# A change to a kernel

A Trainium2 kernel in raw Bass. Each change is traced through the code before it is run; then its result is given, and at the end why.

## The inputs

From the reference program:

~~~python
kernel_name = 'mk_gps_d2_gnn_r16_e8e491'
~~~

The reference program's inputs, by name, type and shape:

~~~text
x: float32 [625, 512]
src: int32 [10000]
dst: int32 [10000]
edge_type_2: int32 [10000]
L0_gnn_basis1: float32 [30, 512, 512]
L0_gnn_att1: float32 [2, 30]
L0_gnn_gate_w1: float32 [2, 512, 1]
L0_gnn_root1: float32 [512, 512]
L0_gnn_bias1: float32 [512]
L0_gnn_basis2: float32 [30, 512, 512]
L0_gnn_att2: float32 [2, 30]
L0_gnn_gate_w2: float32 [2, 512, 1]
L0_gnn_root2: float32 [512, 512]
L0_gnn_bias2: float32 [512]
L0_mix_kqv_w: float32 [512, 1536]
L0_mix_kqv_b: float32 [1536]
L0_mix_proj_w: float32 [512, 512]
L0_mix_proj_b: float32 [512]
L0_mix_n1_g: float32 [512]
L0_mix_n1_b: float32 [512]
L0_mix_n2_g: float32 [512]
L0_mix_n2_b: float32 [512]
L0_mix_mlp_w1: float32 [512, 512]
L0_mix_mlp_b1: float32 [512]
L0_mix_mlp_w2: float32 [512, 512]
L0_mix_mlp_b2: float32 [512]
L0_mix_w: float32 [256, 512]
L0_ffn_router_w: float32 [64, 512]
L0_ffn_w1: float32 [128, 512]
L0_ffn_b1: float32 [128]
L0_ffn_w2: float32 [512, 128]
L0_ffn_b2: float32 [512]
L1_gnn_norm1_g: float32 [512]
L1_gnn_norm1_b: float32 [512]
L1_gnn_norm2_g: float32 [512]
L1_gnn_norm2_b: float32 [512]
L1_gnn_W_conv: float32 [512, 512]
L1_gnn_b_conv: float32 [512]
L1_gnn_Wq: float32 [512, 512]
L1_gnn_Wk: float32 [512, 512]
L1_gnn_Wv: float32 [512, 512]
L1_gnn_Wo: float32 [512, 512]
L1_gnn_proj: float32 [256, 64]
L1_mix_w_qkv: float32 [1536, 512]
L1_mix_w_proj: float32 [512, 512]
L1_mix_b_proj: float32 [512]
L1_ffn_Wg: float32 [512, 8]
L1_ffn_bg: float32 [8]
L1_ffn_W1: float32 [8, 512, 2048]
L1_ffn_b1: float32 [8, 2048]
L1_ffn_W2: float32 [8, 2048, 512]
L1_ffn_b2: float32 [8, 512]
~~~

## The kernel

This version passes the check below. Parts that the changes do not touch are left out, as marked.

~~~python
import concourse.bass as bass
from concourse import mybir
from contextlib import ExitStack
N = 625
H = 512
NE = 10000
P = 125
TT = N // P
KT = H // 128
ET = NE // P
EU = 4
EG = ET // EU
# ... lines 13 to 17 left out
E1, F1 = 8, 2048
HEADS, DH = 8, 64
NA = 128
HALF = ((0, 312), (312, 313))
Y0 = 8
ROW = TT * H
COLW = 626
# ... lines 25 to 34 left out
PSUM_ORDER = [("rng", 1), ("A0", 8), ("hTa", 4), ("A2", 4), ("hTb", 1), ("xnTa", 3), ("A3", 4), ("xnTb", 2), ("A", 4),
              ("kq", 16), ("v", 5), ("wk", 3), ("xdk", 1), ("wq", 3),
              ("ks", 1), ("kptvA", 1), ("xdq", 1), ("kptvB", 1), ("qpT", 5), ("D", 1), ("pv", 2), ("proj", 5),
              ("h2Ta", 2), ("gate1", 1), ("h2Tb", 3), ("m1", 8),
              ("m2", 5), ("Z1", 16), ("h1T", 8), ("gate2", 1), ("h1r", 5), ("Z2b", 3), ("o2", 5),
              ("xfT", 5), ("rt", 1), ("hf", 2), ("pos", 1), ("fy", 5),
# ... lines 41 to 47 stand in the diff
def sum_order(layer):
    order = [(b, r) for b in range(NB - LAST * layer) for r in range(2)]
    return order + [(b, r) for r in range(2) for b in range(NB - LAST * layer, NB)]
SUM_AT = {(layer, b, r): 2 * NB * layer + i + 1 for layer in range(2) for i, (b, r) in enumerate(sum_order(layer))}
USE_OF = {}
for _n, (_layer, _b, _place) in enumerate(BASES):
    USE_OF[_layer, _b] = sum(at == _place for _, _, at in BASES[:_n]) + 1
A_BLOCK = [("A0", 0), ("A0", 4), ("A2", 0), ("A3", 0), ("A", 0)]
ROW_PARTS = ((0, 112), (112, 13))
TURNS = {"o2": (0, 1, 2, 4, 6), "xfT": (3, 5, 7, 8, 9)}
# ... lines 58 to 63 stand in the diff
for _n, _c in PSUM_ORDER:
    TILE0[_n] = _at
    _at += _c
ACT_READS = [("A0", 8), ("hTa", 4), ("A2", 4), ("hTb", 1), ("xnTa", 3), ("A3", 4), ("xnTb", 2), ("A", 4), ("kq", 16), ("v", 5), ("xdk", 1), ("wk", 5), ("ks", 1), ("kptvA", 1), ("xdq", 1), ("wq", 5),
             ("kptvB", 1), ("qpT", 5), ("pv", 2), ("h2Ta", 2), ("gate1", 1), ("h2Tb", 3), ("m1", 8), ("m2", 5),
             ("Z1", 16), ("h1T", 8), ("gate2", 1), ("h1r", 5), ("Z2", 16), ("xfT", 5), ("hf", 2),
             ("xn2a", 2), ("aq", 1), ("xn2b", 3), ("ak", 1), ("av", 1), ("ad", 1), ("uk", 8), ("xbw", 5), ("anT", 7), ("uq", 8), ("conv", 8), ("kv", 3),
             ("qfT", 4), ("xv", 5), ("atT", 1), ("ha", 1), ("xo", 8), ("xeT", 5), ("combT", 2)]
# ... lines 72 to 75 left out
def gps_two_layers(nc, I, out):
# ... lines 77 to 79 left out
    with ctx:
# ... lines 81 to 83 left out
        def S(name):
            if name not in sems:
                sems[name] = ctx.enter_context(nc.semaphore(name))
            return sems[name]
# ... lines 88 to 113 left out
        el_i = sb("el_i", [1, 16], i32)
        b2_split, ones_r = sb("b2_split", [33, H], f32r), sb("ones_r", [33, P], f32r)
        with ExitStack() as before:
# ... lines 117 to 121 left out
            weights = sb_before("weights", [128, 20736])
# ... lines 123 to 126 left out
        xe_hi, xe_lo = half[3], half[4]
        hid_hi, hid_lo = (sb(name, [128, 4, COLW], f32r) for name in ("hid_hi", "hid_lo"))
        sb("_rest_of_AT", [128, 2 * TT * N - 8 * COLW])
        sb("_raw_chunks", [128, 4096])
        ew_hi, ew_lo = (sb(name, [128, 4, 2048], f32r) for name in ("ew_hi", "ew_lo"))
# ... lines 132 to 136 left out
        def wmat(at, k=KT, n=H):
            return weights[:, at:at + k * n].rearrange("p (k n) -> p k n", k=k)
        z2_hi, z2_lo = (half[2], half[3]), (half[5], half[6])
        w2_hi = [t.rearrange("p (k n) -> p k n", k=KT) for t in (ew_hi[:, 1, :], ew_hi[:, 0, :])]
        w2_lo = [ew_hi[:, 2 + r, :].rearrange("p (k n) -> p k n", k=KT) for r in range(2)]
# ... lines 142 to 148 left out
        def rowvec(name, parts=P):
            return slot[7][0:parts, ROWS[name] * H:(ROWS[name] + 1) * H]
        def colvec(name, k):
            return cols[:, COL_AT[name] + k:COL_AT[name] + k + 1]
        x, xn, xnT = row(0), row(1), col(2)
        wrel = [[wmat(4096 + 2048 * (2 * l + r)) for r in range(2)] for l in range(2)]
        kqv_w = wmat(12288, KT, 3 * H)
        proj_w, mlp_w1, mlp_w2 = wmat(12288), wmat(14336), wmat(16384)
# ... lines 157 to 163 stand in the diff
        oh = slot[6][0:P, 0:438 * (EU + 1)].bitcast(f16)
        oh2 = slot[5][0:P, 0:438 * EU].bitcast(f16)
        oh_src = [[ring[:, 876 * u:876 * u + N] for u in range(EU)] for ring in (oh, oh2)]
        oh_dst = [[ring[:, 876 * u + 626:876 * u + 876] for u in range(EU)] for ring in (oh, oh2)]
# ... lines 168 to 171 left out
        dstf, relf = small[0:P, 480:560], small[0:P, 560:640]
        pres, gez = (tmp[0:P, i, 0:TT * ET // 2].bitcast(f16).rearrange("p (j t) -> p j t", j=TT) for i in range(2))
        rank2, held2 = (tmp[0:1, i, 256:256 + 2 * TT * EG].rearrange("p (i j q) -> p i j q", i=2, j=TT) for i in range(2))
        rg = small[0:1, 640:960]
# ... lines 176 to 182 stand in the diff
        conv_hi, conv_lo = (ew_lo[:, b, :].rearrange("p (k n) -> p k n", k=KT) for b in (1, 2))
        Z_AT = (5, 6)
        GATED = ((3, 4), (3, 1))
        h1 = col(4)
        def lin(t, name):
            return t[:, LIN[name], :].rearrange("p (k n) -> p k n", k=KT)
        def wait_split(eng, it, c, part=1):
            if c == 1:
                eng.wait_ge(S("ew_split1"), it + 1)
            else:
                eng.wait_ge(S("ew_split"), 14 * it + (2 * max(c - 1, 0) + part + 1))
        def raw1(c):
# ... lines 195 to 204 stand in the diff
        combT = half[6][0:72, 2, :]
        eb2_split = half[6][0:72, 3, 0:H]
        aqT = slot[1][:, 0:512].rearrange("p (k t) -> p k t", k=KT)
        akT = slot[1][:, 512:1024].rearrange("p (k t) -> p k t", k=KT)
# ... lines 209 to 214 left out
        xbw, xk_row, xv_row, xq, res = row(6), row(6), row(3), col(4), col(5)
# ... lines 216 to 227 left out
        hid = col(5)
        comb = small[0:P, 128:128 + TT * E1].rearrange("p (j e) -> p j e", j=TT)
# ... lines 230 to 236 left out
        HEAD_ORDER = [0, 2, 1, 3, 4, 6, 5, 7]
        def ub(stage, h):
            at = HEAD_ORDER.index(h)
            return B(stage, at // 2)[:, M * (at % 2):M * (at % 2) + M]
# ... lines 241 to 246 left out
        def B(stage, n=0):
            return bank[(TILE0[stage] + n) % 8]
        freed = {}
        for name, count in PSUM_ORDER:
            for n in range(count):
# ... lines 252 to 257 stand in the diff
        for n in range(3):
            freed[TILE0["wk"] + n] = ("wk", min(2 * n + 2, TT))
            freed[TILE0["wq"] + n] = ("wq", min(2 * n + 2, TT))
        for n in range(8):
            freed[TILE0["xo"] + n] = ("xo_low", n + 1)
            freed[TILE0["xpr"] + XP_TILE[n]] = ("xp", n + 1)
        for j in range(TT):
            freed[TILE0["xpr"] + X3_TILE[j]] = ("x3r", j + 1)
# ... lines 266 to 272 stand in the diff
                name, value = freed[g - 8]
                if name in READ0:
                    pe.wait_ge(S("act_read"), READ0[name] + value)
                else:
                    pe.wait_ge(S(name if name.endswith("_low") else name + "_out"), value)
            return B(stage, n)
        block = ctx.enter_context(nc.Block())
        @block.sync
        def _(sp):
            def load(dst, src, name):
                sp.dma_start(dst, src).then_inc(S(name), 16)
            x_rows = I["x"].rearrange("(j p) n -> p j n", p=P)
            for a, n in ROW_PARTS:
                load(edges[a:a + n, :, :], I["edges"][a:a + n, :, :], "edges_in")
            for a, n in ROW_PARTS:
                load(x[a:a + n, :, :], x_rows[a:a + n, :, :], "x_in")
            sp.wait_ge(S("x_in"), 32)
            load(kqv_w, I["L0_mix_kqv_w"].rearrange("(k p) n -> p k n", p=128), "kqv_in")
            load(prm_w, I["prm_wT"].rearrange("(k p) n -> p k n", p=128), "prm_in")
            load(gate_w[:, :, :, :], I["gate_w"], "gate_in")
            load(att[:, :, :, :], I["att"].partition_broadcast(128), "att_in")
            for name in ROWS:
                load(rowvec(name, 128), I["row_" + name].partition_broadcast(128), "rows_in")
            for i, name in enumerate(BIAS_ROWS):
                load(slot[7][64 * i:64 * i + 64, 0:H], I["row_" + name].partition_broadcast(64), "bias4_in")
            bases = [I[f"L0_gnn_basis{layer + 1}"].rearrange("b (k p) n -> b p k n", p=128) for layer in range(2)]
            user = {}
            for layer, b, at in BASES:
                if at in user:
                    sp.wait_ge(S("w_sum"), SUM_AT[user[at][0], user[at][1], 1])
                elif at == 18432:
                    sp.wait_ge(S("psum_full"), filled("wq", 3))
                elif at == 14336:
                    sp.wait_ge(S("psum_full"), filled("m1", 8))
                elif at == 16384:
                    sp.wait_ge(S("psum_full"), filled("m2", 5))
                user[at] = (layer, b)
                load(wmat(at), bases[layer][b], basis_sem(at))
            sp.wait_ge(S("w_sum"), SUM_AT[user[18432][0], user[18432][1], 1])
            load(ffn_rt, I["router_wT"].rearrange("(k p) n -> p k n", p=128), "ffn_in")
            load(ffn_w1, I["ffn_w1T"].rearrange("(k p) n -> p k n", p=128), "ffn_in")
            load(ffn_w2, I["ffn_w2T"], "ffn_in")
            sp.wait_ge(S("w_sum"), 4 * NB)
            load(W_conv, I["L1_gnn_W_conv"].rearrange("(k p) n -> p k n", p=128), "Wconv_in")
            load(Wq, I["L1_gnn_Wq"].rearrange("(k p) n -> p k n", p=128), "Wqkvo_in")
            sp.wait_ge(S("psum_full"), filled("o2", 5))
            load(Wk, I["L1_gnn_Wk"].rearrange("(k p) n -> p k n", p=128), "Wqkvo_in")
            load(Wv, I["L1_gnn_Wv"].rearrange("(k p) n -> p k n", p=128), "Wqkvo_in")
            load(Wo, I["L1_gnn_Wo"].rearrange("(k p) n -> p k n", p=128), "Wqkvo_in")
            load(projT[0:64, :], I["projT"], "projT_in")
            load(projT[64:128, :], I["projT"], "projT_in")
            load(small[0:P, 0:E1], I["L1_ffn_bg"].partition_broadcast(P), "Wg_in")
            load(eb1[:, :], I["eb1"], "eb_in")
            sp.wait_ge(S("psum_full"), filled("fy", 5))
            load(Wg, I["L1_ffn_Wg"].rearrange("(k p) n -> p k n", p=128), "Wg_in")
            sp.wait_ge(S("psum_full"), filled("ak", 1))
            sp.wait_ge(S("conv_split"), 1)
            w_lin = [I["w_projT"] if name == "proj" else I["w_qkvT"][:, H * QKV[name]:H * QKV[name] + H] for name in LIN_ORDER]
            for i in range(4):
                if i >= 2:
                    sp.wait_ge(S("lin_split"), i - 1)
# ... lines 334 to 352 stand in the diff
                e = sp.value_load(el_i[0:1, bass.ds(it + 1, 1)], min_val=0, max_val=E1 - 1)
                for c in range(8):
                    wait_split(sp, it + 1 if c >= 2 else it, (c + 6) % 8)
                    load_chunk(e, c)
            for j in range(TT):
                sp.wait_ge(S("x4"), TT * n_act + (j + 1))
                for a, n in ROW_PARTS:
                    sp.dma_start(out[P * j + a:P * j + a + n, :], x[a:a + n, j, :]).then_inc(S("stored"), 16)
            sp.wait_ge(S("stored"), 32 * TT)
        @block.gpsimd
        def _(pool):
# ... lines 364 to 427 left out
            pool.tensor_tensor(conv_lo, W_conv, conv_hi.bitcast(f32), ALU.subtract).then_inc(S("conv_split"), 1)
# ... lines 429 to 432 left out
            def split_linear(i, used):
                hi, lo = (t[:, LIN[LIN_ORDER[i]], :] for t in (ew_hi, ew_lo))
                raw = weights[:, 2048 * (i % 2):2048 * (i % 2) + 2048]
# ... lines 436 to 438 left out
                pool.tensor_tensor(lo, raw, hi.bitcast(f32), ALU.subtract).then_inc(S("lin_split"), 1)
            pool.wait_ge(S("kmax"), 1)
            pool.partition_all_reduce(amax_kr, amax_k, 128, bass.bass_isa.ReduceOp.max).then_inc(S("kmax_all"), 1)
# ... lines 442 to 447 left out
            link(pool.memset(xe_hi[:, :, N:COLW].bitcast(f32), 0.0))
            pool.memset(xe_lo[:, :, N:COLW].bitcast(f32), 0.0).then_inc(S("pads"), 1)
            pool.memset(eb2_split.bitcast(f32), 0.0).then_inc(S("pads"), 1)
            pool.wait_ge(S("eb2_high"), 2)
            pool.tensor_tensor(eb2_split[64:64 + E1, :], eb2, eb2_split[0:E1, :].bitcast(f32), ALU.subtract).then_inc(S("eb2_low"), 1)
# ... lines 453 to 455 left out
            for j in range(TT):
                pool.wait_ge(S("xe_col"), j + 1)
                pool.wait_ge(S("act_read"), READ0["xeT"] + j + 1)
                pool.tensor_tensor(xe_lo[:, :, P * j:P * j + P], col(2)[:, :, P * j:P * j + P],
# ... lines 460 to 472 stand in the diff
                act.dma_start(dst, src).then_inc(S(name), 16)
            step = [0]
            def link(ins):
                step[0] += 1
                ins.then_inc(S("act_step"), 1)
                act.wait_ge(S("act_step"), step[0])
            def sqrt_for(n, e):
                act.wait_ge(S("ln_var"), n + 1)
                act.activation(sd[:, :] if e == 2 else sd[0:P, :], mv[0:P, :, 1:2].rearrange("p j o -> p (j o)"), ACT.Sqrt,
                               bias=eps[0:P, e:e + 1]).then_inc(S("ln_std"), 1)
            def sqrt_of_tile(name, e, j):
                act.wait_ge(S(name + "_var"), j + 1)
                act.activation(sd[0:P, j:j + 1], mv[0:P, j, 1:2], ACT.Sqrt, bias=eps[0:P, e:e + 1]).then_inc(S(name + "_std"), 1)
# ... lines 486 to 488 left out
            def copy_out(stage, n, dst, src, func=ACT.Copy, **kw):
                act.wait_ge(S("psum_full"), filled(stage, n + 1))
                act.activation(dst, src, func, **kw).then_inc(S("act_read"), 1)
            load(cols[:, :], I["cols"], "cols_in")
            act.wait_ge(S("consts"), 1)
            act.wait_ge(S("x_in"), 32)
            for j in range(TT):
                ins = act.activation(xn[:, j, :], x[:, j, :], ACT.Copy, accum_out=x_sum[:, j:j + 1])
            link(ins)
            link(act.activation(x_mean, x_sum, ACT.Copy, scale=-1.0 / H))
# ... lines 499 to 501 left out
            act.activation(sd[0:P, :], x_sum, ACT.Sqrt, bias=eps[0:P, 0:1], scale=1.0 / H).then_inc(S("x_std"), 1)
            act.wait_ge(S("h_var"), 1)
            act.activation(sd[0:P, :], hv, ACT.Sqrt, bias=eps[0:P, 1:2], scale=1.0 / H).then_inc(S("h_std"), 1)
            for j in range(TT):
                act.activation(xn[:, j, :], x[:, j, :], ACT.Identity, scale=rs[0:P, j:j + 1], bias=nmr[:, j:j + 1]).then_inc(S("xn_row"), 1)
            act.wait_ge(S("h_rs"), 1)
            for j in range(TT):
                act.wait_ge(S("xn_row"), j + 1)
                act.activation(row(3)[:, j, :], xn[:, j, :], ACT.Copy, scale=hv[:, j:j + 1]).then_inc(S("h_row"), 1)
# ... lines 511 to 544 left out
            act.activation(bias4[:, :], slot[7][:, 0:H], ACT.Copy).then_inc(S("bias4_high"), 1)
# ... lines 546 to 548 left out
            def exps(w, xd, dst, xdv):
                copy_out(xd, 0, xdv, B(xd)[0:P, 0:TT])
                act.wait_ge(S("act_read"), READ0[xd] + 1)
                for j in range(TT):
                    act.wait_ge(S("psum_full"), filled(w, j // 2 + 1))
                    act.activation(dst[:, j, :], B(w, j // 2)[0:P, M * (j % 2):M * (j % 2) + M], ACT.Exp,
                                   bias=xdv[:, j:j + 1]).then_inc(S("act_read"), 1)
# ... lines 556 to 594 left out
            for r in range(2):
                if r:
                    act.wait_ge(S("x_y"), 80)
                for j in range(TT):
                    act.activation(row(3 + r)[:, j, :], xn[:, j, :], ACT.Copy, scale=gates[:, 0, j, r:r + 1]).then_inc(S("xg1"), 1)
# ... lines 600 to 602 left out
            for l, Z in enumerate(("Z1", "Z2")):
                if l == 1:
# ... lines 605 to 611 left out
                    for j in range(TT):
                        act.wait_ge(S("psum_full"), filled("h1r", j + 1))
                        act.activation(row(GATED[1][0])[:, j, :], B("h1r", j)[0:P, :], ACT.Copy, scale=gates[:, 1, j, 0:1]).then_inc(S("xg2"), 1)
                        copy_out("h1r", j, row(GATED[1][1])[:, j, :], B("h1r", j)[0:P, :], ACT.Copy, scale=gates[:, 1, j, 1:2])
                for n in range(16):
# ... lines 617 to 619 left out
                    else:
                        Z2_filled(act, n)
                        act.activation(col(Z_AT[r])[:, m, a:a + w], Z2_bank(n)[:, 0:w], ACT.Copy).then_inc(S("act_read"), 1)
                    if l == 1 and n % 8 == 7:
                        act.wait_ge(S("act_read"), READ0["Z2"] + n + 1)
                        act.activation(z2_hi[r][:, :, 0:N], col(Z_AT[r])[:, :, 0:N], ACT.Copy).then_inc(S("o2_high"), 1)
                    if l == 1 and n in (11, 13):
                        act.wait_ge(S("w_sum"), SUM_AT[1, NB - 1, (n - 11) // 2])
                        act.activation(w2_hi[(n - 11) // 2], wrel[1][(n - 11) // 2], ACT.Copy).then_inc(S("o2_high"), 1)
# ... lines 629 to 655 left out
            act.activation(sd[:, 0:KT], mv[:, 0:KT, 1:2].rearrange("p j o -> p (j o)"), ACT.Sqrt, bias=eps[:, 0:1]).then_inc(S("bn_std"), 1)
            for k in range(KT):
                act.wait_ge(S("bn1"), k + 1)
                act.activation(xb_hi[:, k, 0:N], col(3)[:, k, 0:N], ACT.Copy).then_inc(S("xb_high"), 1)
# ... lines 660 to 662 left out
            for h in HEAD_ORDER:
                act.activation(ke[:, h, :], ub("uk", h), ACT.Exp, bias=abias_k[:, h:h + 1]).then_inc(S("act_read"), 1)
# ... lines 665 to 669 left out
            for h in HEAD_ORDER:
                act.activation(qe[:, h, :], ub("uq", h), ACT.Exp, bias=abias_q[:, h:h + 1]).then_inc(S("act_read"), 1)
# ... lines 672 to 690 left out
            for n in range(8):
                m, (a, w) = by_half(n)
                copy_out("xo", n, hid_hi[:, m, a:a + w], B("xo", n)[:, 0:w])
            act.wait_ge(S("bn_var"), 2)
            act.activation(sd[:, 0:KT], mv[:, 0:KT, 1:2].rearrange("p j o -> p (j o)"), ACT.Sqrt, bias=eps[:, 0:1]).then_inc(S("bn_std"), 1)
            act.wait_ge(S("eb_in"), 32)
            act.wait_ge(S("pads"), 2)
            act.activation(eb2_split[0:E1, :], eb2, ACT.Copy).then_inc(S("eb2_high"), 1)
            act.activation(eb2_split[32:32 + E1, :], eb2, ACT.Copy).then_inc(S("eb2_high"), 1)
            for j in range(TT + 1):
                if j < TT:
                    sqrt_of_tile("xe_row", 0, j)
                if j:
                    tile = B("xeT", j - 1)[:, 0:KT * P].rearrange("p (k t) -> p k t", k=KT)
                    act.wait_ge(S("psum_full"), filled("xeT", j))
                    act.activation(col(2)[:, :, P * j - P:P * j], tile, ACT.Copy).then_inc(S("xe_col"), 1)
                    copy_out("xeT", j - 1, xe_hi[:, :, P * j - P:P * j], tile)
# ... lines 708 to 726 stand in the diff
                act.wait_ge(S("eh_out"), 32 * it + 1)
# ... lines 728 to 740 stand in the diff
        def _(dve):
            step = [0]
            def link(ins):
                step[0] += 1
# ... lines 745 to 747 left out
            def layernorm(src, dst, name, wait=None):
                for j in range(TT):
                    if wait:
                        dve.wait_ge(S(wait), j + 1)
# ... lines 752 to 759 left out
                for j in range(TT):
                    dve.tensor_scalar(dst[:, j, :], src[:, j, :], mv[0:P, j, 0:1], rs[0:P, j:j + 1],
                                      ALU.subtract, ALU.mult).then_inc(S(name), 1)
            def layernorm_by_tile(src, dst, name, make, at_once=False):
                def normalise(j):
                    dve.wait_ge(S(name + "_std"), j + 1)
                    link(dve.reciprocal(rs[0:P, j:j + 1], sd[0:P, j:j + 1]))
                    dve.tensor_scalar(dst[:, j, :], src[:, j, :], mv[0:P, j, 0:1], rs[0:P, j:j + 1], ALU.subtract, ALU.mult)\
# ... lines 768 to 813 left out
            dve.tensor_tensor(pres[:, 0:TT - 1, :], gez[:, 0:TT - 1, :], gez[:, 1:TT, :], ALU.subtract).then_inc(S("presence"), 1)
# ... lines 815 to 853 left out
            def sum_bases(layer, first, last):
                for b, r in sum_order(layer)[first:last]:
                    at = place[layer, b]
                    dve.wait_ge(S(basis_sem(at)), 16 * USE_OF[layer, b])
# ... lines 858 to 873 left out
            dve.tensor_tensor(b2_split[32:33, :], rowvec("ffn_b2", 128)[32:33, :], b2_split[32:33, :].bitcast(f32),
                              ALU.subtract).then_inc(S("b2_split"), 1)
# ... lines 876 to 888 left out
            def y_row(j):
                dve.wait_ge(S(f"proj_bias{j}"), 16)
                dve.wait_ge(S("psum_full"), filled("proj", j + 1))
                dve.scalar_tensor_tensor(row(4)[:, j, :], B("proj", j)[0:P, :], rD[:, j:j + 1], row(3)[:, j, :],
                                         ALU.mult, ALU.add).then_inc(S("proj_out"), 1)
# ... lines 894 to 899 left out
            for i, r in ((1, 0), (2, 0), (3, 1), (4, 1)):
                dve.wait_ge(S("o2_high"), i)
                if i in (1, 4):
                    dve.tensor_tensor(z2_lo[r][:, :, 0:N], col(Z_AT[r])[:, :, 0:N], z2_hi[r][:, :, 0:N].bitcast(f32),
                                      ALU.subtract).then_inc(S("o2_low"), 1)
                else:
                    dve.tensor_tensor(w2_lo[r], wrel[1][r], w2_hi[r].bitcast(f32), ALU.subtract).then_inc(S("o2_low"), 1)
# ... lines 907 to 941 left out
            dve.tensor_tensor(T[1], T[0], mx8[:, :, 0:1].to_broadcast([P, TT, E0]), ALU.subtract).then_inc(S("gap"), 1)
# ... lines 943 to 964 left out
            def lower_half(k):
                dve.wait_ge(S("xb_high"), k + 1)
                dve.tensor_tensor(xb_lo[:, k, 0:N], col(3)[:, k, 0:N], xb_hi[:, k, 0:N].bitcast(f32), ALU.subtract).then_inc(S("xb_low"), 1)
# ... lines 968 to 976 left out
            dve.scalar_tensor_tensor(abias_k, adiag[:, 8:16], -1.0, amax_kr, ALU.mult, ALU.subtract).then_inc(S("phi_bias"), 1)
# ... lines 978 to 984 left out
            dve.scalar_tensor_tensor(abias_q, adiag[:, 0:8], -1.0, amax_q, ALU.mult, ALU.subtract).then_inc(S("phi_bias"), 1)
# ... lines 986 to 991 left out
            dve.tensor_tensor(hid_lo[:, :, 0:N], col(2)[:, :, 0:N], hid_hi[:, :, 0:N].bitcast(f32), ALU.subtract).then_inc(S("xn2_split"), 1)
# ... lines 993 to 999 left out
            def phi_min(n):
                dve.wait_ge(S("psum_full"), filled("xk", n + 1) if n < TT else filled("xq", n - TT + 1))
# ... lines 1002 to 1019 left out
            for n in range(2):
                dve.wait_ge(S("psum_full"), filled("at", n + 1))
# ... lines 1022 to 1043 left out
            for n in range(8):
                m, (a, w) = by_half(n)
                dve.wait_ge(S("act_read"), READ0["xo"] + n + 1)
                dve.tensor_tensor(hid_lo[:, m, a:a + w], B("xo", n)[:, 0:w], hid_hi[:, m, a:a + w].bitcast(f32),
                                  ALU.subtract).then_inc(S("xo_low"), 1)
# ... lines 1049 to 1065 left out
            U = [table(6, i, E1) for i in range(6)]
            dve.wait_ge(S("psum_full"), filled("el", 1))
            dve.wait_ge(S("Wg_in"), 32)
            dve.tensor_tensor(U[0], B("el")[0:P, 0:TT * E1].rearrange("p (j e) -> p j e", j=TT),
                              small[0:P, 0:E1].unsqueeze(1).to_broadcast([P, TT, E1]), ALU.add).then_inc(S("el_out"), 1)
            dve.wait_ge(S("el_out"), 1)
            largest(U[0])
            link(dve.tensor_tensor(U[1], U[0], mx8[:, :, 1:2].to_broadcast([P, TT, E1]), ALU.is_ge))
            sel = U[5].rearrange("p j e -> p (j e)")[:, 0:E1]
            dve.tensor_reduce(sel, U[1].rearrange("p j e -> p e j"), AX.X, ALU.add).then_inc(S("selected"), 1)
            dve.tensor_tensor(eexp, top2, top1, ALU.subtract).then_inc(S("gap"), 1)
            for i, (name, first) in enumerate((("y_mm", Y0), ("eh_out", 1), ("hid_split", 1))):
                dve.memset(small[0:1, 1015 + i:1016 + i], 0.0).then_inc(S(name), first)
            dve.wait_ge(S("psum_full"), filled("en", 1))
            key1, srt = small[0:1, 808:816], small[0:1, 816:824]
            dve.scalar_tensor_tensor(key1, B("en")[0:1, 0:E1], 0.5, rev, ALU.is_ge, ALU.mult).then_inc(S("en_out"), 1)
# ... lines 1082 to 1084 left out
            link(dve.tensor_scalar(key1, key1, float(E1), None, ALU.add))
            dve.tensor_copy(el_i[0:1, 0:8], key1).then_inc(S("elist"), 1)
            dve.wait_ge(S("elist"), 1)
            link(dve.tensor_scalar(srt, srt, 0.5, None, ALU.is_ge))
# ... lines 1089 to 1094 stand in the diff
            link(dve.tensor_tensor(b2, s1, eexp, ALU.mult))
            dve.tensor_tensor(U[2], U[2], bc(s1, E1), ALU.mult)
            link(dve.tensor_tensor(U[3], U[3], bc(b2, E1), ALU.mult))
            link(dve.tensor_tensor(comb, U[2], U[3], ALU.add))
            dve.wait_ge(S("pads"), 3)
            high, low, again = (comb72[:, :, 32 * i:32 * i + E1] for i in range(3))
            dve.tensor_copy(again, comb)
            link(dve.tensor_copy(high, comb))
            dve.tensor_tensor(low, comb, high.bitcast(f32), ALU.subtract).then_inc(S("comb"), 1)
            for j in range(TT):
                dve.wait_ge(S("psum_full"), filled("eb2", j + 1))
# ... lines 1106 to 1122 stand in the diff
                        dve.wait_ge(S("y_last"), (TT - 1) * it + j + 1)
                    else:
# ... lines 1125 to 1130 stand in the diff
                for i, (a, b) in enumerate(pairs):
                    ins = pe.matmul(out, a, b, start=i == 0, stop=i == len(pairs) - 1)
                return ins
            def tile_to_cols(stage, n, j, src, ready):
# ... lines 1135 to 1139 left out
            def cols_out(stage, w, at, act_in, tiles=KT, n0=0, k_in=KT):
                for m in range(tiles):
                    for hf, (a, wd) in enumerate(HALF):
                        n = n0 + 2 * m + hf
                        bk = claim(pe, stage, n)
                        group(bk[:, 0:wd], [(w[:, k, at + 128 * m:at + 128 * m + 128], act_in[:, k, a:a + wd])
                                            for k in range(k_in)]).then_inc(S("psum_full"), 1)
            def rows_out(stage, act_in, w, at=0, k_in=KT, width=H):
                for j in range(TT):
                    bk = claim(pe, stage, j)
                    group(bk[0:P, 0:width], [(act_in[:, k, P * j:P * j + P], w[:, k, at:at + width])
                                             for k in range(k_in)]).then_inc(S("psum_full"), 1)
            def split_cols(out, wh, wl, th, tl, m, a):
                w = 314 if a else 312
                return group(out[:, 0:w], [(wt[:, k, 128 * m:128 * m + 128], t[:, k, a:a + w]) for k in range(KT)
                                           for wt, t in ((wh, th), (wh, tl), (wl, th))])
            def split_rows_out(stage, name):
                wh, wl = lin(ew_hi, name), lin(ew_lo, name)
                for j in range(TT):
                    bk = claim(pe, stage, j)
                    group(bk[0:P, :], [(t[:, k, P * j:P * j + P], wt[:, k, :]) for k in range(KT)
                                       for t, wt in ((hid_hi, wh), (hid_hi, wl), (hid_lo, wh))]).then_inc(S("psum_full"), 1)
# ... lines 1162 to 1171 left out
            group(bk[0:1, 0:TT * ET], [(ones16[0:P, 0:1], pres.rearrange("p j t -> p (j t)"))]).then_inc(S("psum_full"), 1)
            for j in range(TT):
                stage, n = A_BLOCK[j]
                parts = [(B(stage, n + q), q // 2, HALF[q % 2]) for q in range(4)]
# ... lines 1176 to 1257 left out
            for c in range(2):
                bk = claim(pe, "pv", c)
                group(bk[:, :], [(vtkp[:, k, 128 * c:128 * c + 128], proj_w[:, k, :]) for k in range(KT)]).then_inc(S("psum_full"), 1)
# ... lines 1261 to 1268 left out
            for n in range(8):
# ... lines 1270 to 1272 left out
                group(bk[:, 0:w], [(mlp_w1[:, k, 128 * m:128 * m + 128], col(5)[:, k, a:a + w]) for k in range(KT)]).then_inc(S("psum_full"), 1)
# ... lines 1274 to 1362 left out
            cols_out("hf", ffn_w1, 0, col(2), tiles=1)
# ... lines 1364 to 1368 left out
            pe.wait_ge(S("act_read"), READ0["hf"] + 2)
            pe.wait_ge(S("b2_split"), 1)
            for j in range(TT):
                bk = claim(pe, "fy", j)
                group(bk[0:P, :], [(ones_r[:, :], b2_split[:, :]), (hfT[:, P * j:P * j + P], ffn_w2)]).then_inc(S("psum_full"), 1)
# ... lines 1374 to 1392 left out
            group(bk[:, :], [(col(2)[:, k, 0:NA], Wv[:, k, :]) for k in range(KT)]).then_inc(S("psum_full"), 1)
# ... lines 1394 to 1433 left out
            for n in range(8):
                m, (a, w) = n // 2, HALF[n % 2]
                bk = claim(pe, "conv", n)
                group(bk[:, 0:w], [(xbw[:, i, 128 * m:128 * m + 128], An[:, i, a:a + w]) for i in range(TT)]).then_inc(S("psum_full"), 1)
# ... lines 1438 to 1475 left out
            for n in range(8):
                m, (a, w) = by_half(n)
                split_cols(claim(pe, "xq", n), lin(ew_hi, "q"), lin(ew_lo, "q"), hid_hi, hid_lo, m, a).then_inc(S("psum_full"), 1)
            pe.wait_ge(S("xkv_out"), 1)
            for n in range(8):
# ... lines 1481 to 1483 left out
                group(bk[:, 0:w], [(kvb[:, m, :], xq[:, m, a:a + w])]).then_inc(S("psum_full"), 1)
            pe.wait_ge(S("lin_split"), 4)
            def projected(n):
# ... lines 1487 to 1489 left out
                split_cols(bk, lin(ew_hi, "proj"), lin(ew_lo, "proj"), hid_hi, hid_lo, m, a).then_inc(S("psum_full"), 1)
# ... lines 1491 to 1502 left out
            def expert_logits(j):
                pe.wait_ge(S("xe_col"), j + 1)
                return group(B("el")[0:P, E1 * j:E1 * j + E1], [(col(2)[:, k, P * j:P * j + P], Wg[:, k, :]) for k in range(KT)])
            pe.wait_ge(S("Wg_in"), 32)
            for j in range(TT):
                tile_to_cols("xeT", j, j, row(1), "xe_row")
                if j == 1:
                    claim(pe, "el")
                if j:
                    expert_logits(j - 1)
            expert_logits(TT - 1).then_inc(S("psum_full"), 1)
# ... lines 1514 to 1562 stand in the diff
_PLAIN = ["x", "L0_gnn_basis1", "L0_gnn_basis2", "L0_gnn_root1", "L0_gnn_root2", "L0_mix_kqv_w",
          "L0_mix_proj_w", "L0_mix_mlp_w1", "L0_mix_mlp_w2", "L1_gnn_Wq", "L1_gnn_Wk", "L1_gnn_Wv", "L1_gnn_Wo", "L1_gnn_W_conv",
          "L1_ffn_Wg", "L1_ffn_bg", "L1_ffn_W1", "L1_ffn_W2", "L1_ffn_b2"]
def kernel(**inputs):
    import numpy as _np
# ... lines 1568 to 1572 left out
    by_feature = dict({n: g[src] for n, src in _COLS.items()}, kq_b=g["L0_mix_kqv_b"][:2 * H])
# ... lines 1574 to 1584 left out
    laid["eb1"] = g["L1_ffn_b1"].reshape(E1, F1 // 128, 128).transpose(2, 0, 1).reshape(128, E1 * F1 // 128)
    for name, src in (("v_b", g["L0_mix_kqv_b"][2 * H:]), ("proj_b", g["L0_mix_proj_b"]), ("mlp_b2", g["L0_mix_mlp_b2"]),
# ... lines 1587 to 1597 left out
~~~

## The check

Each version is built for the chip and then run in the instruction-level simulator with its race detector on. The run must end, and the outputs must be finite and agree with the reference within bounds. A version can fail by a data race, a semaphore race, a deadlock, NaN or inf, wrong values, a read of memory that it has not written, or a refusal by the build. The simulator fills memory that was never written with NaN and refuses most reads of bytes that still belong to an earlier tile.

## Change 1, to the kernel above

~~~diff
--- before.py
+++ after.py
@@ -41,7 +41,7 @@
               ("xn2a", 2), ("aq", 1), ("xn2b", 3), ("ak", 1), ("av", 1), ("uk", 4), ("ad", 1), ("xbw", 5), ("anT", 7), ("uq", 4), ("conv", 8), ("kv", 3),
               ("qfT", 4), ("xk", 5), ("at", 2), ("xv", 5), ("atT", 1), ("xkv", 1), ("ha", 1),
               ("xq", 8), ("xo", 8), ("xpr", 13),
-              ("xeT", 5), ("el", 1), ("en", 1), ("combT", 2), ("eb2", 5), ("eh", 3)]
+              ("xeT", 5), ("el", 1), ("en", 1), ("eh", 3), ("wait", 3), ("combT", 2), ("again", 3), ("eb2", 5)]
 BASES = [(0, b, (0, 2048, 8192, 10240)[b % 4]) for b in range(NB)]
 BASES += [(1, b, at) for b, at in enumerate([18432, 0, 2048, 14336] + [(16384, 18432, 0, 2048, 14336)[b % 5] for b in range(NB - 4)])]
 LAST = 4
@@ -58,6 +58,7 @@
 XP_TILE, X3_TILE = (0, 1, 2, 3, 4, 6, 8, 9), (5, 7, 10, 11, 12)
 def by_half(n):
     return n % 4, HALF[n // 4]
+UNCOUNTED = {"combT": 6, "eb2": 9}
 def basis_sem(at):
     return f"basis_in{at // 2048}"
 TILE0, _at = {}, 0
@@ -157,7 +158,7 @@
         root = [wmat(12288), wmat(12288)]
         prm_w = wmat(18432, KT, M)
         ffn_rt, ffn_w1, ffn_w2 = wmat(19456, KT, E0), wmat(19712, KT, F0), weights[:, 20224:20736]
-        Wq, Wk, Wv, Wo = wmat(2048), wmat(8192), wmat(4096), wmat(6144)
+        Wq, Wk, Wv, Wo = wmat(2048), wmat(8192), wmat(4096), wmat(10240)
         W_conv = wmat(0)
         projT = weights[:, 18432:18432 + M]
         Wg = wmat(20480, KT, E1)
@@ -176,7 +177,7 @@
         AT0 = AT[:, 0, :, :].rearrange("p j s -> p (j s)")
         AT1 = AT[:, 1, :, :].rearrange("p j s -> p (j s)")
         An = AT[:, 1, :, :]
-        LIN = {"k": 0, "v": 2, "q": 3, "proj": 1}
+        LIN = {"k": 0, "v": 2, "q": 1, "proj": 3}
         LIN_ORDER = ["k", "v", "q", "proj"]
         QKV = {"q": 0, "k": 1, "v": 2}
         xb_hi, xb_lo = half[5], half[3]
@@ -195,10 +196,15 @@
             return wmat(2048 * (c % 2), KT, 256)
         def raw2(c):
             return wmat(2048 * (c % 2) + 1024, 2, H)
+        candidates = weights[:, 2048:2048 + 1024 * E1].rearrange("p (q f) -> p q f", f=128)
+        def chunk_block(c):
+            return (c + 3) % 4
+        def first_part(t, f):
+            return t[:, chunk_block(0), 0:1024].rearrange("p (k f) -> p k f", k=KT)[:, :, 128 * f:128 * f + 128]
         def w1_half(t, f):
-            return t[:, f // 2 % 4, 0:1024].rearrange("p (k f) -> p k f", k=KT)[:, :, 128 * (f % 2):128 * (f % 2) + 128]
+            return t[:, chunk_block(f // 2), 0:1024].rearrange("p (k f) -> p k f", k=KT)[:, :, 128 * (f % 2):128 * (f % 2) + 128]
         def w2_half(t, f):
-            return t[:, f // 2 % 4, 1024 + H * (f % 2):1024 + H * (f % 2) + H]
+            return t[:, chunk_block(f // 2), 1024 + H * (f % 2):1024 + H * (f % 2) + H]
         eb1 = sb("eb1", [128, E1 * F1 // 128])
         eb1_now = sb("eb1_now", [128, F1 // 128])
         eb2 = slot[7][0:E1, 520:1032]
@@ -252,6 +258,7 @@
                 freed[TILE0[name] + n] = (name, n + 1)
         for n in range(3):
             freed[TILE0["Z2b"] + n] = ("Z2", 16)
+            freed[TILE0["wait"] + n] = ("xeT", n + 3)
         for n in range(4):
             freed[TILE0["uk"] + n] = ("uk", 2 * n + 2)
             freed[TILE0["uq"] + n] = ("uq", 2 * n + 2)
@@ -266,7 +273,7 @@
         def filled(stage, count):
             if stage in TURNS:
                 return TILE0["o2"] + TURNS[stage][count - 1] + 1
-            return TILE0[stage] + count
+            return TILE0[stage] + count - UNCOUNTED.get(stage, 0)
         def claim(pe, stage, n=0):
             g = TILE0[stage] + n
             if g >= 8:
@@ -334,19 +341,26 @@
                 load(wmat(2048 * (i % 2)), w_lin[i].rearrange("(k p) n -> p k n", p=128), f"lin_in{i % 2}")
             sp.wait_ge(S("psum_full"), filled("ha", 1))
             load(eb2, I["L1_ffn_b2"], "eb_in")
-            sp.wait_ge(S("elist"), 1)
+            sp.wait_ge(S("psum_full"), filled("xq", 8))
             sp.wait_ge(S("lin_split"), 4)
             w1v = I["L1_ffn_W1"].rearrange("e (k p) f -> e p k f", p=128)
+            for e in range(E1):
+                for f in range(2):
+                    load(candidates[:, 8 * e + 4 * f:8 * e + 4 * f + 4, :], w1v[e, :, :, 128 * f:128 * f + 128], "cand_in")
+            sp.wait_ge(S("elist"), 1)
             w2v = I["L1_ffn_W2"].rearrange("e (f p) n -> e p f n", p=128)
-            def load_chunk(e, c):
+            def load_chunk(e, c, first=False):
                 w1c, w2c = raw1(c), raw2(c)
-                sp.dma_start(w1c, w1v[bass.ds(e, 1), :, :, 256 * c:256 * c + 256].rearrange("o p k f -> (o p) k f")).then_inc(S(f"ew_in{c % 2}"), 16)
+                if not first:
+                    sp.dma_start(w1c, w1v[bass.ds(e, 1), :, :, 256 * c:256 * c + 256].rearrange("o p k f -> (o p) k f")).then_inc(S(f"ew_in{c % 2}"), 16)
                 sp.dma_start(w2c, w2v[bass.ds(e, 1), :, 2 * c:2 * c + 2, :].rearrange("o p f n -> (o p) f n")).then_inc(S(f"ew2_in{c % 2}"), 16)
             e = sp.value_load(el_i[0:1, 0:1], min_val=0, max_val=E1 - 1)
             for c in range(8):
-                if c >= 2:
+                if c == 1:
+                    sp.wait_ge(S("first_low"), 2)
+                elif c:
                     wait_split(sp, 0, c - 2)
-                load_chunk(e, c)
+                load_chunk(e, c, first=c == 0)
             sp.wait_ge(S("elist"), 2)
             n_act = sp.value_load(el_i[0:1, 8:9], min_val=2, max_val=E1)
             with sp.Fori(0, n_act - 1) as it:
@@ -460,13 +474,21 @@
                                    xe_hi[:, :, P * j:P * j + P].bitcast(f32), ALU.subtract).then_inc(S("xe_low"), 1)
             pool.wait_ge(S("elist"), 2)
             n_act = pool.value_load(el_i[0:1, 8:9], min_val=2, max_val=E1)
-            with pool.Fori(0, n_act) as it:
+            def lower_halves(it, first=False):
                 for c in (0, 2, 3, 4, 5, 6, 7):
                     for part in range(2):
+                        if first and c == part == 0:
+                            continue
                         at = 1024 * part
                         pool.wait_ge(S("ew_high"), 16 * it + (2 * c + part + 1))
-                        pool.tensor_tensor(ew_lo[:, c % 4, at:at + 1024], weights[:, 2048 * (c % 2) + at:2048 * (c % 2) + at + 1024],
-                                           ew_hi[:, c % 4, at:at + 1024].bitcast(f32), ALU.subtract).then_inc(S("ew_split"), 1)
+                        if first and c == 0:
+                            pool.wait_ge(S("first_low"), 2)
+                        ins = pool.tensor_tensor(ew_lo[:, chunk_block(c), at:at + 1024], weights[:, 2048 * (c % 2) + at:2048 * (c % 2) + at + 1024],
+                                                 ew_hi[:, chunk_block(c), at:at + 1024].bitcast(f32), ALU.subtract)
+                        ins.then_inc(S("ew_split"), 2 if first and c == 0 else 1)
+            lower_halves(0, first=True)
+            with pool.Fori(0, n_act - 1) as it:
+                lower_halves(it + 1)
         @block.scalar
         def _(act):
             def load(dst, src, name):
@@ -708,19 +730,45 @@
             act.wait_ge(S("gap"), 2)
             act.activation(eexp, eexp, ACT.Exp).then_inc(S("gap_exp"), 1)
             link(act.activation(small[0:1, 1010:1011], eps[0:1, 0:1], ACT.Silu))
+            act.wait_ge(S("elist"), 1)
+            act.wait_ge(S("cand_in"), 16 * 2 * E1)
+            e = act.value_load(el_i[0:1, 0:1], min_val=0, max_val=E1 - 1)
+            for f in range(2):
+                act.activation(first_part(ew_hi, f), candidates[:, bass.ds(8 * e + 4 * f, 4), :], ACT.Copy).then_inc(S("first_high"), 1)
+            act.activation(eb1_now[:, :], eb1[:, bass.ds(16 * e, 16)], ACT.Copy).then_inc(S("eb1_now"), 1)
             for n in range(2):
                 w = (500, 125)[n]
                 copy_out("combT", n, combT[:, 500 * n:500 * n + w], B("combT", n)[0:72, 0:w])
             act.wait_ge(S("elist"), 2)
             n_act = act.value_load(el_i[0:1, 8:9], min_val=2, max_val=E1)
-            def split_chunk(it, c):
+            def split_chunk(it, c, parts=(0, 1)):
                 act.wait_ge(S("y_mm"), 16 * it + 2 * c - 6 + Y0)
-                for part, name in enumerate(("ew_in", "ew2_in")):
-                    act.wait_ge(S(f"{name}{c % 2}"), 64 * it + 16 * (c // 2) + 16)
+                for part in parts:
+                    held = 16 if part == 0 and c % 2 == 0 else 0
+                    act.wait_ge(S(("ew_in", "ew2_in")[part] + str(c % 2)), 64 * it + 16 * (c // 2) + 16 - held)
                     at = 2048 * (c % 2) + 1024 * part
-                    act.activation(ew_hi[:, c % 4, 1024 * part:1024 * part + 1024], weights[:, at:at + 1024], ACT.Copy)\
+                    act.activation(ew_hi[:, chunk_block(c), 1024 * part:1024 * part + 1024], weights[:, at:at + 1024], ACT.Copy)\
                         .then_inc(S("ew_high"), 1)
-            with act.Fori(0, n_act) as it:
+            def silu(it, f):
+                for hf in range(2):
+                    a, w = ((0, 312), (312, 314))[hf]
+                    n = 2 * f + hf
+                    act.wait_ge(S("hid_split"), 16 * it + max(f - 3, 0) + 1)
+                    act.wait_ge(S("eh_mm"), 32 * it + n + 1)
+                    act.activation(hid[:, f % 4, a:a + w], B("eh", n % 3)[:, 0:w], ACT.Silu,
+                                   bias=eb1_now[:, f:f + 1]).then_inc(S("eh_out"), 1)
+            act.wait_ge(S("eh_out"), 1)
+            act.wait_ge(S("eb1_now"), 1)
+            for f in range(16):
+                silu(0, f)
+                if f == 0:
+                    split_chunk(0, 0, parts=(1,))
+                elif f < 4:
+                    split_chunk(0, f)
+                elif f % 2 == 0 and f < 12:
+                    split_chunk(0, f // 2 + 2)
+            with act.Fori(0, n_act - 1) as rest:
+                it = rest + 1
                 e = act.value_load(el_i[0:1, bass.ds(it, 1)], min_val=0, max_val=E1 - 1)
                 split_chunk(it, 0)
                 split_chunk(it, 1)
@@ -728,13 +776,7 @@
                 act.activation(eb1_now[:, :], eb1[:, bass.ds(16 * e, 16)], ACT.Copy).then_inc(S("eb1_now"), 1)
                 act.wait_ge(S("eb1_now"), it + 1)
                 for f in range(16):
-                    for hf in range(2):
-                        a, w = ((0, 312), (312, 314))[hf]
-                        n = 2 * f + hf
-                        act.wait_ge(S("hid_split"), 16 * it + max(f - 3, 0) + 1)
-                        act.wait_ge(S("eh_mm"), 32 * it + n + 1)
-                        act.activation(hid[:, f % 4, a:a + w], B("eh", n % 3)[:, 0:w], ACT.Silu,
-                                       bias=eb1_now[:, f:f + 1]).then_inc(S("eh_out"), 1)
+                    silu(it, f)
                     if f % 2 == 0 and f < 12:
                         split_chunk(it, f // 2 + 2)
         @block.vector
@@ -1089,6 +1131,11 @@
             link(dve.tensor_reduce(key1[:, 0:1], srt, AX.X, ALU.add))
             dve.tensor_copy(el_i[0:1, 8:9], key1[:, 0:1]).then_inc(S("elist"), 1)
             one_hots(U[0], E1, U[2:4], idx)
+            e = dve.value_load(el_i[0:1, 0:1], min_val=0, max_val=E1 - 1)
+            for f in range(2):
+                dve.wait_ge(S("first_high"), f + 1)
+                dve.tensor_tensor(first_part(ew_lo, f), candidates[:, bass.ds(8 * e + 4 * f, 4), :], first_part(ew_hi, f).bitcast(f32),
+                                  ALU.subtract).then_inc(S("first_low"), 1)
             dve.wait_ge(S("gap_exp"), 2)
             link(dve.tensor_scalar(s1, eexp, 1.0, None, ALU.add))
             link(dve.reciprocal(s1, s1))
@@ -1106,17 +1153,18 @@
                 dve.tensor_tensor(x[:, j, :], B("eb2", j)[0:P, :], x[:, j, :], ALU.add).then_inc(S("x4"), 1)
             dve.wait_ge(S("elist"), 2)
             n_act = dve.value_load(el_i[0:1, 8:9], min_val=2, max_val=E1)
-            with dve.Fori(0, n_act) as it:
-                e = dve.value_load(el_i[0:1, bass.ds(it, 1)], min_val=0, max_val=E1 - 1)
+            def second_chunk(it):
                 dve.wait_ge(S("ew_high"), 16 * it + 4)
-                dve.tensor_tensor(ew_lo[:, 1, :], weights[:, 2048:4096], ew_hi[:, 1, :].bitcast(f32), ALU.subtract).then_inc(S("ew_split1"), 1)
-                for f in range(16):
-                    dve.wait_ge(S("y_mm"), 16 * it + f - 3 + Y0)
-                    dve.wait_ge(S("eh_out"), 32 * it + 2 * f + 3)
-                    dve.tensor_copy(hid_hi[:, f % 4, :], hid[:, f % 4, :]).then_inc(S("hid_high"), 1)
-                    dve.wait_ge(S("hid_high"), 16 * it + f + 1)
-                    dve.tensor_tensor(hid_lo[:, f % 4, :], hid[:, f % 4, :], hid_hi[:, f % 4, :].bitcast(f32),
-                                      ALU.subtract).then_inc(S("hid_split"), 1)
+                dve.tensor_tensor(ew_lo[:, chunk_block(1), :], weights[:, 2048:4096], ew_hi[:, chunk_block(1), :].bitcast(f32),
+                                  ALU.subtract).then_inc(S("ew_split1"), 1)
+            def split_hidden(it, f):
+                dve.wait_ge(S("y_mm"), 16 * it + f - 3 + Y0)
+                dve.wait_ge(S("eh_out"), 32 * it + 2 * f + 3)
+                dve.tensor_copy(hid_hi[:, f % 4, :], hid[:, f % 4, :]).then_inc(S("hid_high"), 1)
+                dve.wait_ge(S("hid_high"), 16 * it + f + 1)
+                dve.tensor_tensor(hid_lo[:, f % 4, :], hid[:, f % 4, :], hid_hi[:, f % 4, :].bitcast(f32),
+                                  ALU.subtract).then_inc(S("hid_split"), 1)
+            def add_expert(it, e):
                 dve.wait_ge(S("x4"), TT * it + TT)
                 for j in range(TT):
                     if j < TT - 1:
@@ -1125,6 +1173,17 @@
                         dve.wait_ge(S("y_mm"), 16 * it + 16 + Y0)
                     dve.scalar_tensor_tensor(x[:, j, :], B("eb2", j)[0:P, :], comb[:, j, bass.ds(e, 1)], x[:, j, :],
                                              ALU.mult, ALU.add).then_inc(S("x4"), 1)
+            for f in range(16):
+                split_hidden(0, f)
+                if f == 1:
+                    second_chunk(0)
+            add_expert(0, e)
+            with dve.Fori(0, n_act - 1) as rest:
+                e = dve.value_load(el_i[0:1, bass.ds(rest + 1, 1)], min_val=0, max_val=E1 - 1)
+                second_chunk(rest + 1)
+                for f in range(16):
+                    split_hidden(rest + 1, f)
+                add_expert(rest + 1, e)
         @block.tensor
         def _(pe):
             def group(out, pairs):
@@ -1514,49 +1573,59 @@
             bk = claim(pe, "en")
             pe.wait_ge(S("selected"), 1)
             group(bk[0:1, 0:E1], [(ones[0:P, 0:1], table(6, 5, E1).rearrange("p j e -> p (j e)")[:, 0:E1])]).then_inc(S("psum_full"), 1)
+            for n in range(3):
+                claim(pe, "eh", n)
+            pe.wait_ge(S("xe_low"), 5)
+            def hidden(it, f, hf):
+                a, w = ((0, 312), (312, 314))[hf]
+                n = 2 * f + hf
+                pe.wait_ge(S("eh_out"), 32 * it + max(n - 2, 0) + 1)
+                wh, wl = w1_half(ew_hi, f), w1_half(ew_lo, f)
+                group(B("eh", n % 3)[:, 0:w], [(wt[:, k, :], xt[:, k, a:a + w]) for k in range(KT)
+                                                for wt, xt in ((wh, xe_hi), (wh, xe_lo), (wl, xe_hi))]).then_inc(S("eh_mm"), 1)
+            def output(it, f):
+                if f % 2 == 0:
+                    wait_split(pe, it, f // 2)
+                pe.wait_ge(S("hid_split"), 16 * it + f + 2)
+                for j in range(TT):
+                    hh, hl = (t[:, f % 4, P * j:P * j + P] for t in (hid_hi, hid_lo))
+                    products = ((hh, w2_half(ew_hi, f)), (hh, w2_half(ew_lo, f)), (hl, w2_half(ew_hi, f)))
+                    for i, (a, b) in enumerate(products):
+                        ins = pe.matmul(B("eb2", j)[0:P, :], a, b, start=f == 0 and i == 0, stop=f == 15 and i == 2)
+                    if f == 15 and j < TT - 1:
+                        ins.then_inc(S("y_last"), 1)
+                ins.then_inc(S("y_mm"), 1)
+            def expert(it, f0):
+                for f in range(f0, 16):
+                    if f % 2 == 0:
+                        wait_split(pe, it, f // 2, part=0)
+                    for hf in range(2):
+                        hidden(it, f, hf)
+                    if f == 1:
+                        pe.wait_ge(S("x4"), TT * it + TT)
+                    if f:
+                        output(it, f - 1)
+                output(it, 15)
+            pe.wait_ge(S("first_low"), 1)
+            hidden(0, 0, 0)
             pe.wait_ge(S("comb"), 1)
             for n in range(2):
                 bk = claim(pe, "combT", n)
                 for j in ((0, 1, 2, 3), (4,))[n]:
                     ins = pe.transpose(bk[0:72, P * (j % 4):P * (j % 4) + P], comb72[:, j, :].bitcast(f32), ident[0:P, 0:P])
                 ins.then_inc(S("psum_full"), 1)
+            hidden(0, 0, 1)
             pe.wait_ge(S("act_read"), READ0["combT"] + 2)
             pe.wait_ge(S("eb2_low"), 1)
             for j in range(TT):
                 bk = claim(pe, "eb2", j)
                 group(bk[0:P, :], [(combT[:, P * j:P * j + P], eb2_split)]).then_inc(S("psum_full"), 1)
-            for n in range(3):
-                claim(pe, "eh", n)
+            pe.wait_ge(S("first_low"), 2)
             pe.wait_ge(S("elist"), 2)
-            pe.wait_ge(S("xe_low"), 5)
             n_act = pe.value_load(el_i[0:1, 8:9], min_val=2, max_val=E1)
-            with pe.Fori(0, n_act) as it:
-                def output(f):
-                    if f % 2 == 0:
-                        wait_split(pe, it, f // 2)
-                    pe.wait_ge(S("hid_split"), 16 * it + f + 2)
-                    for j in range(TT):
-                        hh, hl = (t[:, f % 4, P * j:P * j + P] for t in (hid_hi, hid_lo))
-                        products = ((hh, w2_half(ew_hi, f)), (hh, w2_half(ew_lo, f)), (hl, w2_half(ew_hi, f)))
-                        for i, (a, b) in enumerate(products):
-                            ins = pe.matmul(B("eb2", j)[0:P, :], a, b, start=f == 0 and i == 0, stop=f == 15 and i == 2)
-                        if f == 15 and j < TT - 1:
-                            ins.then_inc(S("y_last"), 1)
-                    ins.then_inc(S("y_mm"), 1)
-                for f in range(16):
-                    if f % 2 == 0:
-                        wait_split(pe, it, f // 2, part=0)
-                    for hf, (a, w) in enumerate(((0, 312), (312, 314))):
-                        n = 2 * f + hf
-                        pe.wait_ge(S("eh_out"), 32 * it + max(n - 2, 0) + 1)
-                        wh, wl = w1_half(ew_hi, f), w1_half(ew_lo, f)
-                        group(B("eh", n % 3)[:, 0:w], [(wt[:, k, :], xt[:, k, a:a + w]) for k in range(KT)
-                                                        for wt, xt in ((wh, xe_hi), (wh, xe_lo), (wl, xe_hi))]).then_inc(S("eh_mm"), 1)
-                    if f == 1:
-                        pe.wait_ge(S("x4"), TT * it + TT)
-                    if f:
-                        output(f - 1)
-                output(15)
+            expert(0, 1)
+            with pe.Fori(0, n_act - 1) as rest:
+                expert(rest + 1, 0)
 _COLS = {"n1_g": "L0_mix_n1_g", "n1_b": "L0_mix_n1_b", "n2_g": "L0_mix_n2_g", "n2_b": "L0_mix_n2_b", "mlp_b1": "L0_mix_mlp_b1",
          "bias1": "L0_gnn_bias1", "ffn_b1": "L0_ffn_b1", "b_conv": "L1_gnn_b_conv", "g1": "L1_gnn_norm1_g", "b1n": "L1_gnn_norm1_b",
          "g2": "L1_gnn_norm2_g", "b2n": "L1_gnn_norm2_b", "b_proj": "L1_mix_b_proj"}
~~~

### Trace

**Step 1. Hunks, in order.**
1. `PSUM_ORDER`: `eh` moves before `combT`; placeholder stages `wait` (3) and `again` (3) are added; `eb2` is last.
2. `UNCOUNTED = {"combT": 6, "eb2": 9}`.
3. `Wo` moves from 6144 to 10240.
4. `LIN`: `q` takes block 1, `proj` block 3.
5. `candidates` views weights[2048:10240]; `chunk_block(c) = (c+3)%4`; `first_part` is new; `w1_half` and `w2_half` use the new blocks.
6. `freed` entries for `wait`.
7. `filled` subtracts `UNCOUNTED`.
8. sync: 16 candidate loads on `cand_in`; chunk 0 omits its W1 load; chunk 1 waits on `first_low`.
9. gpsimd: expert 0 is peeled and chunk 0 part 0 skipped; `ew_split` rises by 2 for part 1.
10. scalar: `first_high` copies, early `eb1_now`, `parts`, `held`, peeled expert 0 with splits placed among the silus.
11. vector: `first_low` subtractions; peeled expert 0 with `second_chunk(0)` after f=1.
12. tensor: early `eh` claims, `hidden(0,0,·)` around `combT`, peeled `expert(0, 1)`.

**Step 2. PSUM places.** Let T be the `xeT` base. Then `el` is T+5, `en` T+6, `eh` T+7..9, `wait` T+10..12, `combT` T+13..14, `again` T+15..17, `eb2` T+18..22. Relative to T modulo 8, `eh` has banks 7, 0, 1, `combT` 5, 6, and `eb2` 2, 3, 4, 5, 6. Does `eb2` ever meet `eh`? The sets are disjoint. `eb2` 0..2 look up T+10..12, freed by `("xeT", n + 3)`, that is, copies 3, 4, 5, whose banks are 2, 3, 4. `eb2` 3 and 4 look up the `combT` tiles. `combT` looks up `el` and `en`. Uncounted tiles before `combT` are 3+3=6, and before `eb2` 9, as the constants say.

**Step 3. Where do the weight views lie?** Allocation lines 117 to 121 and 123 to 126 are left out. The placeholders suggest `_raw_chunks` over weights[0:4096], `ew_hi` over 4096:12288 and `ew_lo` over 12288:20480. The in-place `w2_lo[r]` and `wrel[1][r]` pair fits this. On that reading candidates cover raw chunk 1 and `ew_hi` blocks 0, 1, 2. Linear `k`, `v`, `q` use blocks 0, 2, 1, and sync waits for `filled("xq", 8)` and for `lin_split` 4 before overwriting. `proj` and `Wo` both sit in block 3, outside the candidates. The waits inside `split_linear` are left out; `Wo` and `proj` shared a block before as well, so that pairing is kept.

**Step 4. Candidates against later chunk writes.** Chunk 1's raw load overwrites the candidates of experts 0 and 1, and its high half goes to block 0, over experts 2 and 3. Can either run before the readers finish? Sync waits `first_low` 2 before chunk 1; each `first_low` follows its `first_high`. Scalar waits `ew_in1` before writing block 0. Both readers are therefore ordered. Chunk 0's W2 goes to weights[1024:2048], outside the candidates.

**Step 5. First part.** Scalar waits `cand_in` at 16·2·8=256, and 16 loads deliver exactly that. It copies rows 8e+4f to 8e+4f+3, at most 63 of 64. Vector waits `first_high` f+1, and PE waits `first_low` 1 for `hidden(0,0,0)`, which reads only columns 0..127. The initial `eh_out` 1 from the memset satisfies that call's wait. `w1_half` of f=0 and 1 lies in block 3, matching `first_part`.

**Step 6. `ew_in` counts.** In expert 0, W1 loads on slot 0 are chunks 2, 4, 6, so chunk 2 waits 16·1+16-16=16. Chunk 1 waits `ew_in1` 16. For expert 1 chunk 0 the wait is 64+16-16=64: three loads give 48 and the fourth 64. `held` makes these agree.

**Step 7. `ew_split` counts.** Chunk 0 part 1 adds 2, standing for both parts, so the pool's seven chunks still total 14. `wait_split(.., 0, 0)` needs 2 and receives it.

**Step 8. `ew_high` counts.** Was the same allowance made here? The scalar code calls `split_chunk(0, 0, parts=(1,))`, and each part does `.then_inc(S("ew_high"), 1)`. The skipped part 0 increments `first_high` instead. After chunk 0 the value is 1; after chunk 1 it is 3; chunk 2 part 0 makes it 4. The consumers are unchanged: pool waits 2c+part+1, so chunk 0 part 1 asks for 2, and `second_chunk(0)` has `dve.wait_ge(S("ew_high"), 16 * it + 4)`. The semaphore is one behind. The passing code delivered 16 per trip to the same thresholds, so no seed is supplied there, and the changed seeding lines memset only `y_mm`, `eh_out` and `hid_split`.

**Step 9. Does the lag only delay, or does it close a cycle?** Expert 0 by hand:
- Scalar: silu(0,0), chunk 0 part 1 (`ew_high` 1); silu(0,1), `split_chunk(0, 1)` (3). Its `y_mm` wait is 4, below the seed 8, and sync supplies chunk 1 after `first_low` 2.
- Pool: the wait for 2 is met by chunk 1 part 0, so `ew_split` becomes 2.
- PE: hidden f=0 and f=1 are issued, so `eh_mm` is 4; after the `x4` wait, output(0) can run.
- Vector: split_hidden(0,0) and (0,1) need `eh_out` 3 and 5, given by seed 1 plus four silus. Then `second_chunk(0)` waits for `ew_high` 4, and the value is 3.
- Scalar, f=2: `silu(0, f)` comes before `split_chunk(0, f)`, and waits `eh_mm` 5.
- PE, f=2: `wait_split(pe, it, f // 2, part=0)` with c=1 is `ew_split1` >= 1, before `hidden(0,2,0)` can give `eh_mm` 5.
- `ew_split1` is incremented only by `second_chunk`.

Vector waits for scalar's chunk 2, scalar waits for PE, and PE waits for vector. No other engine increments any of the three semaphores. Had the count been 4 after chunk 1, vector would have passed.

**Step 10. Remaining trips.** Even without that cycle, the final expert would end with `ew_high` at 16·n_act-1, while pool's chunk 7 part 1 waits for 16·n_act. That is a second permanent stall from the same count. Late `ew_high` makes its waits stricter, so it exposes no read. Chunk 4 into block 3 waits `y_mm` 10, two outputs past the seed, which protects chunk 0.

**Step 11. Weighing.** The placement, candidate reuse and bank plan hold on the printed lines, with the hidden `split_linear` waits as the residual doubt. The missing `ew_high` increment is certain on every schedule and stops expert 0 at f=2. The forecast is a deadlock among vector, scalar and PE.

Verdict before the run: it deadlocks (chance of passing: 3 in 100).

### Result

The version deadlocked.

~~~text
DeadlockException: Deadlock detected!
simulate(): machine quiescent with 19 timeline(s) still parked — deadlock:
  core 0 I-1461: parked on SemWait { wait: SyncWait { sync_type: semaphore, id: 206, ant_name: Some("eh_mm"), wait_mode: sem_ge_imm, wait_value: Some(5), wait_reg: None }, receive_overhead_ns: 8 }
  core 0 I-3391: parked on SemWait { wait: SyncWait { sync_type: semaphore, id: 166, ant_name: Some("ew_high"), wait_mode: sem_ge_imm, wait_value: Some(4), wait_reg: None }, receive_overhead_ns: 7 }
  core 0 I-6069: parked on SemWait { wait: SyncWait { sync_type: semaphore, id: 135, ant_name: Some("ew_split1"), wait_mode: sem_ge_imm, wait_value: Some(1), wait_reg: None }, receive_overhead_ns: 12 }
  core 0 I-652: parked on SemWait { wait: SyncWait { sync_type: semaphore, id: 166, ant_name: Some("ew_high"), wait_mode: sem_ge_imm, wait_value: Some(5), wait_reg: None }, receive_overhead_ns: 35 }
[cut]
~~~

## Trying a fix

Steps 8 and 9 found it: `eh_mm` 5 is scalar's wait, `ew_split1` 1 the tensor engine's, `ew_high` 4 vector's; `ew_high` 5 is pool's for chunk 2. `split_chunk(0, 0, parts=(1,))` must supply both parts' counts, as pool's `ew_split` already does.

~~~diff
--- before.py
+++ after.py
@@ -749,5 +749,5 @@
                     at = 2048 * (c % 2) + 1024 * part
                     act.activation(ew_hi[:, chunk_block(c), 1024 * part:1024 * part + 1024], weights[:, at:at + 1024], ACT.Copy)\
-                        .then_inc(S("ew_high"), 1)
+                        .then_inc(S("ew_high"), 2 if len(parts) == 1 else 1)
             def silu(it, f):
                 for hf in range(2):
~~~

The lone part of chunk 0 now raises `ew_high` to 2, chunk 1 to 4 and expert 0 to 16, so `second_chunk(0)` passes and every later threshold matches its copy. Pool may read chunk 0's second part at 2, after that copy is complete. No later wait becomes early. The remaining risk is a fault behind the stall: the reuse of the candidate area, or an ordering in the later trips that the stopped run never reached. Chance of passing: 86 in 100.

The patched version passed the check.

The run confirms that the doubled increment cures the stall and that the later trips end with values in bounds; the patched version was not run on a chip. The patch adds no wait and gives up no overlap or part of the change. Pool's `ew_split` already makes the same allowance, so no second place needs mending. The candidate area, the moved blocks and the bank plan passed together with the patch; no run tested one of them alone.

## Why change 1 failed

The rule comes from the code: `16 * it + (2 * c + part + 1)` in pool and `16 * it + 4` in vector count two parts per chunk, so while those thresholds stand, a part that is skipped must still be counted. Before the change each trip split both parts of all eight chunks and gave 16, so no threshold could fall behind.

The W1 part needs no further wait, because `first_high` and `first_low` already order it. A chip would hang as well; the Trainium skill's page on debugging hangs lists unsatisfiable semaphore waits as a cause (not run).

The trace in hindsight. The forecast was right. Step 9 decided it, on the count from step 8. One phrase is false: step 8 says "the changed seeding lines memset only", but those `dve.memset` lines are not in the diff and are unchanged; what they seed is stated correctly. Step 10's second stall recounts as 15 + 16·(n_act-1) = 16·n_act-1 against 16·n_act; the patched version does not have it, since its first trip gives 16. Step 3 rested on a guess at omitted allocations and on the left-out waits inside `split_linear`. The patched version's run shows no fault from that layout in the simulator.

To carry over. When a peeled first trip skips one part of a counted split, recompute the semaphore value after each chunk against every consumer's unchanged threshold, then follow the first unmet wait round the engines.
